# A change to a kernel

A Trainium2 kernel in raw Bass. Each change is traced through the code before it is run; then its result is given, and at the end why.

## The inputs

From the reference program:

~~~python
kernel_name = 'mk_sandwich_d1_jaxref_r8_98fb61'
~~~

The reference program's inputs, by name, type and shape:

~~~text
L0_attn_x: float32 [1, 2048, 128]
L0_attn_W_hg: float32 [256, 128]
L0_attn_W_out: float32 [128, 128]
L0_ffn_wqkv: float32 [2, 128, 1536]
L0_ffn_q_scale: float32 [2, 64]
L0_ffn_k_scale: float32 [2, 64]
L0_ffn_wo: float32 [2, 512, 128]
L0_ffn_ln_g: float32 [2, 128]
L0_ffn_ln_b: float32 [2, 128]
L0_ffn_w1: float32 [2, 128, 682]
L0_ffn_b1: float32 [2, 682]
L0_ffn_w2: float32 [2, 341, 128]
L0_ffn_b2: float32 [2, 128]
~~~

## The kernel

This version passes the check below. Parts that the changes do not touch are left out, as marked.

~~~python
from contextlib import ExitStack
import numpy as np
import concourse.bass as bass
from concourse import mybir
F32 = mybir.dt.float32
F32R = mybir.dt.float32r
BF16 = mybir.dt.bfloat16
I32 = mybir.dt.int32
ALU = mybir.AluOpType
ACT = mybir.ActivationFunctionType
AX = mybir.AxisListType
P = 128
DIM = 128
N = 2048
HEADS, DH, WINDOW = 8, 64, 64
INNER = HEADS * DH
PAIRS = HEADS // 2
HID = int(DIM * 4 * 2 / 3)
DEPTH = 2
TILES = N // P
GT = 4
GROUPS = TILES // GT
GTOK = GT * P
LAST = DEPTH * GROUPS
# ... lines 25 to 41 left out
    both = lambda a, b: np.concatenate([a, b], axis=1)
# ... lines 43 to 45 left out
def constant_block():
# ... lines 47 to 49 left out
    first = band & (c >= WINDOW)
    m = lambda ok: np.where(ok, 0.0, MASKED)
    return np.concatenate([np.eye(P), m(band), m(first)], axis=1).astype(np.float32)
def sandwich_kernel(nc, x, w_hg_t, w_out_t, wqkv, wo, ln_g, ln_b, w1, b1, w2, b2,
                    tables, head_scales, consts, out):
    ctx = ExitStack()
    with ctx:
        def sb(name, shape, dt=F32):
# ... lines 58 to 70 stand in the diff
        mask_bf = [sb(f"mask_bf{i}", [P, GT * P], BF16) for i in range(2)]
        zeros = sb("zeros", [P, P])
# ... lines 73 to 75 left out
        wqkv_raw = [sb(f"wqkv_raw{l}", [P, 3 * INNER]) for l in range(DEPTH)]
        wqkv_hi = [sb(f"wqkv_hi{l}", [P, 3 * INNER], F32R) for l in range(DEPTH)]
        w1_raw = [sb(f"w1_raw{l}", [P, 2 * HID]) for l in range(DEPTH)]
        w1_hi = [sb(f"w1_hi{l}", [P, 2 * HID], F32R) for l in range(DEPTH)]
        wqkv_lo = [sb(f"wqkv_lo{l}", [P, 3 * INNER], F32R) for l in range(DEPTH)]
        w1_lo = [sb(f"w1_lo{l}", [P, 2 * HID], F32R) for l in range(DEPTH)]
        wo_sb = [sb(f"wo_sb{l}", [P, 4, DIM]) for l in range(DEPTH)]
        w2_sb = [sb(f"w2_sb{l}", [P, 3, DIM]) for l in range(DEPTH)]
        lngb = [sb(f"lngb{l}", [P, 2]) for l in range(DEPTH)]
        b1_sb = [sb(f"b1_sb{l}", [P, 6]) for l in range(DEPTH)]
# ... lines 86 to 91 stand in the diff
        sig_gate = sb("sig_gate", [P, GTOK])
        sig_hidden = sb("sig_hidden", [P, GTOK])
# ... lines 94 to 101 stand in the diff
        ss = sb("ss", [P, 2 * HEADS])
        rn = sb("rn", [P, 2 * HEADS + GT])
        nw_x, nw_t = sb("nw_x", [P, TILES + GT]), sb("nw_t", [P, TILES + GT])
        floored = sb("floored", [P, 2 * HEADS + GT])
        minus_half = sb("minus_half", [P, 2 * HEADS])
        eps = sb("eps", [P, TILES])
        mix_floored = sb("mix_floored", [P, TILES + GT])
        dev = sb("dev", [P, TILES + GT])
# ... lines 110 to 134 left out
        shift = sb("shift", [P, TILES])
        bank = [ctx.enter_context(nc.psum_tensor(f"bank{i}", [P, 512], F32)) for i in range(4)]
        upper = ctx.enter_context(nc.psum_tensor("upper", [P, 4, 512], F32))
        bank += [upper[:, i, :] for i in range(4)]
        mix_out = upper
# ... lines 140 to 142 left out
        misc_bank = bank[7]
# ... lines 144 to 146 left out
        ht_bank, h2t_bank = bank[3], bank[4]
        y_bank = bank[3]
        init_done = sem("init_done")
        consts_in, w_mix_in, w_ffn_in = sem("consts_in"), sem("w_mix_in"), sem("w_ffn_in")
# ... lines 151 to 170 stand in the diff
        q_done, k_done, v_done = sem("q_done"), sem("k_done"), sem("v_done")
        q_rot, k_rot, squared, rn_ready = sem("q_rot"), sem("k_rot"), sem("squared"), sem("rn_ready")
# ... lines 173 to 180 left out
        wo_done, xa_ready = sem("wo_done"), sem("xa_ready")
        h2_in, carry_in, h2_ready = sem("h2_in"), sem("carry_in"), sem("h2_ready")
        h2t_done, h2t_saved, h2_split = sem("h2t_done"), sem("h2t_saved"), sem("h2_split")
# ... lines 184 to 190 stand in the diff
        block = ctx.enter_context(nc.Block())
        def need(eng, s, value):
            if isinstance(value, int) and value <= 0:
                return
            eng.wait_ge(s, value)
            if eng.engine == mybir.EngineType.SP and not isinstance(value, int):
                settle(eng)
        def settle(eng):
            eng.sem_inc(settled[eng.engine.name], 1)
# ... lines 200 to 210 left out
        def passes(eng, body, steps=None):
# ... lines 212 to 225 left out
        class Steps:
            def __init__(self, eng, s):
                self.eng, self.sem, self.base, self.n = eng, s, 0, 0
            def mark(self, ins):
                ins.then_inc(self.sem, 1)
                self.n += 1
            def catch_up(self):
                self.eng.wait_ge(self.sem, self.base + self.n)
            def link(self, ins):
                self.mark(ins)
                self.catch_up()
# ... lines 237 to 246 left out
        PIECES = 5
        @block.sync
        def _(sp):
            for g in range(GROUPS):
                sp.dma_start(x_in[:, GT * g:GT * g + GT, :], by_group(x)[g]).then_inc(x_in_done[g], 16)
# ... lines 252 to 254 left out
            for l in range(DEPTH):
                sp.dma_start(wqkv_raw[l][:, :], wqkv[l]).then_inc(w_big_in[l], 16)
                sp.dma_start(w1_raw[l][:, :], w1[l]).then_inc(w_big_in[l], 16)
            sp.dma_start(tab_raw[:, :, :], tables[0]).then_inc(tab_in, 16)
            sp.dma_start(head_scale[:, :], head_scales[0:1].broadcast_to([P, TABW])).then_inc(tab_in, 16)
            for l in range(DEPTH):
                sp.dma_start(wo_sb[l][:, :, :], wo[l].rearrange("(c p) d -> p c d", p=P)).then_inc(w_ffn_in, 16)
                sp.dma_start(w2_sb[l][:, 0:2, :], w2[l][0:256].rearrange("(c p) d -> p c d", p=P)).then_inc(w_ffn_in, 16)
                sp.dma_start(w2_sb[l][0:TAIL, 2, :], w2[l][256:HID]).then_inc(w_ffn_in, 16)
# ... lines 264 to 266 left out
                for part in range(2):
                    for c, (c0, cn) in enumerate(CHUNKS):
# ... lines 269 to 291 stand in the diff
                sp.dma_start(h2[0:1, :, 64:128], x_attn[P - 1:P, 0:GT, 64:128]).then_inc(h2_in, 16)
                sp.dma_start(h2[:, :, 0:64], x_attn[:, 1:GT + 1, 0:64]).then_inc(h2_in, 16)
                sp.dma_start(h2[1:113, :, 64:128], x_attn[0:112, 1:GT + 1, 64:128]).then_inc(h2_in, 16)
                sp.dma_start(h2[113:128, :, 64:128], x_attn[112:127, 1:GT + 1, 64:128]).then_inc(h2_in, 16)
            def load_carry(F):
                need(sp, h2_in, 64 * (F + 1))
                ends = isinstance(F, int) and F % GROUPS == GROUPS - 1
# ... lines 299 to 343 stand in the diff
                        sp.dma_start(v_mid[cur.slot][0:64, :], v_tok[(cur.slot - 1) % GT][64:128, :]).then_inc(v_mid_in[cur.slot], 16)
                        sp.dma_start(v_mid[cur.slot][64:128, :], v_tok[cur.slot][0:64, :]).then_inc(v_mid_in[cur.slot], 16)
                    if ffn:
# ... lines 347 to 361 stand in the diff
            pool.memset(k_t[:, :, 0:WINDOW], 0.0).then_inc(k_carried, 1)
            pool.memset(v_tok[GT - 1][:, :], 0.0).then_inc(init_done, 1)
# ... lines 364 to 368 left out
            pool.tensor_tensor(w_hg_lo[:, :], w_hg_raw[:, :], w_hg_hi[:, :].bitcast(F32), ALU.subtract).then_inc(w_mix_split, 1)
            def low_part(l, n, done):
# ... lines 371 to 381 stand in the diff
                pool.tensor_tensor(group_tiles(x_in, g), group_tiles(x_in, g), group_tiles(normed, g), ALU.add).then_inc(x1_ready, 1)
            def scale_table(G, j):
                pool.wait_ge(tab_in, 32 * (G + 1))
                pool.tensor_tensor(tab[:, j, :], tab_raw[:, j, :], head_scale[:, :], ALU.mult).then_inc(tab_ready, 1)
# ... lines 386 to 401 stand in the diff
                pool.tensor_scalar(floored[:, 0:2 * HEADS], ss[:, :], NORM_FLOOR, None, ALU.max).then_inc(ss_floored, 1)
                pool.wait_ge(ss_floored, t + 1)
                pool.tensor_tensor(rn[:, 0:2 * HEADS], floored[:, 0:2 * HEADS], minus_half[:, :], ALU.pow).then_inc(rn_ready, 1)
            def deviation_roots(n, variance_in, floored_in, done):
                pool.wait_ge(variance_in, n)
                pool.tensor_tensor(floored[:, 2 * HEADS:], mean_var[:, 0:GT, 1], eps[:, 0:GT], ALU.add).then_inc(floored_in, 1)
                pool.wait_ge(floored_in, n)
                pool.tensor_tensor(rn[:, 2 * HEADS:], floored[:, 2 * HEADS:], minus_half[:, 0:GT], ALU.pow).then_inc(done, 1)
            pool.wait_ge(init_done, 5)
            def body(G, layer):
                number = isinstance(G, int)
                for j in range(GT):
                    cur = At(G, j, 0, layer)
                    t = cur.t
                    if cur.valid:
# ... lines 417 to 419 left out
                        pool.tensor_tensor(rot[cur.par][:, :, 0:32], rot_cos[:, :, 0:32], rot_sin[:, :, 32:64], ALU.add).then_inc(rot_added, 1)
                        pool.tensor_tensor(rot[cur.par][:, :, 32:64], rot_cos[:, :, 32:64], rot_sin[:, :, 0:32], ALU.add).then_inc(rot_added, 1)
# ... lines 422 to 427 left out
                    if j == 3 and (G > GROUPS if number else layer == DEPTH - 1):
                        deviation_roots(G - GROUPS, y_var, y_floored, y_dev)
                    if cur.valid:
                        pool.wait_ge(rn_ready, t + 1)
                        pool.wait_ge(rot_added, 2 * (t + 1))
                        pool.tensor_tensor(rot[cur.par][:, :, :], rot[cur.par][:, :, :],
# ... lines 434 to 450 stand in the diff
                        settle(pool)
                        if cur.first:
                            pool.memset(k_t[:, :, 0:WINDOW], 0.0).then_inc(k_carried, 1)
                        else:
                            pool.tensor_copy(k_t[:, :, 0:WINDOW], k_t[:, :, GTOK:GTOK + WINDOW]).then_inc(k_carried, 1)
                    if j == 3 and (G > GROUPS if number else layer == DEPTH - 1):
                        g = G - 1 - GROUPS
                        pool.wait_ge(y_normed, g + 1)
                        pool.tensor_tensor(y_out[:, :, :], y_out[:, :, :], group_tiles(x_in, g), ALU.add).then_inc(out_ready, 1)
# ... lines 460 to 462 left out
        def _(pe):
# ... lines 464 to 474 left out
            def mixer_project(g):
# ... lines 476 to 478 left out
                for n, b in enumerate((q_bank, k_bank)):
                    cols = slice(n * P, (n + 1) * P)
# ... lines 481 to 497 left out
                mixer_out(g)
# ... lines 499 to 509 stand in the diff
                for half, (b, ready) in enumerate(((qt_bank, qt_done), (kt_bank, kt_done))):
                    for p in range(PAIRS):
                        h = half * HEADS + 2 * p
                        last = pe.transpose(b[:, p * P:(p + 1) * P], rot[a.par][:, h:h + 2, :].rearrange("p h d -> p (h d)"), ident)
# ... lines 514 to 520 left out
            def project_qkv(a):
                pe.wait_ge(ht_hi, a.group + 1)
                pe.wait_ge(ht_lo, a.group + 1)
# ... lines 524 to 565 left out
            def mix_values(a):
# ... lines 567 to 571 left out
                for h in range(HEADS):
                    head = 2 * (h % PAIRS) + h // PAIRS
                    cols = slice(head * DH, (head + 1) * DH)
# ... lines 575 to 583 left out
            def feed_forward(F, layer, t_now):
                taken = min(t_now, DEPTH * TILES) if isinstance(F, int) else t_now
                pe.wait_ge(h2t_saved, 2 * F + 1)
                for c, (c0, cn) in enumerate(CHUNKS):
# ... lines 588 to 591 left out
                    if c == 2:
                        pe.wait_ge(ot_saved, min(t_now - 3, DEPTH * TILES) if isinstance(F, int) else t_now - 3)
                        pe.wait_ge(xa_ready, min(t_now - 4, DEPTH * TILES) if isinstance(F, int) else t_now - 4)
                        pe.wait_ge(o_ready, min(t_now - 2, DEPTH * TILES) if isinstance(F, int) else t_now - 2)
# ... lines 596 to 600 left out
                for c, (c0, cn) in enumerate(CHUNKS):
                    pe.wait_ge(gated_done, 3 * F + c + 1)
                    for k in range(GT):
                        rows = cn + 1 if c == 2 else cn
                        last = pe.matmul(y_bank[:, k * P:(k + 1) * P], gated[0:rows, c, k * P:(k + 1) * P],
# ... lines 606 to 608 left out
            pe.wait_ge(init_done, 5)
# ... lines 610 to 620 stand in the diff
                    cur, prev, mid, done, after = (At(G, j, back, layer) for back in range(5))
                    ffn = j == 2 and not (number and G < 1)
                    if cur.valid:
                        project_qkv(cur)
                    if after.valid:
                        project_out(after)
                    if mid.valid:
# ... lines 628 to 634 stand in the diff
                        transpose_qk(prev)
                    if done.valid:
                        transpose_o(done)
                    if mid.valid:
                        mix_values(mid)
                    if prev.valid:
                        pe.wait_ge(q_saved, prev.t + 1)
                        pe.wait_ge(k_saved, prev.t + 1)
                    if j == 0 and not (number and not 0 <= G < LAST - 1):
# ... lines 644 to 649 stand in the diff
                        feed_forward(G - 1, (G - 1) // GROUPS if number else layer, cur.t + 1 if not number
                                     else min(cur.t + 1, DEPTH * TILES + 4))
            passes(pe, body)
        @block.scalar
        def _(act):
            act.wait_ge(w_mix_in, 32)
            act.copy(w_hg_hi[:, :], w_hg_raw[:, :]).then_inc(w_mix_high, 1)
            def high_parts(l):
                act.wait_ge(w_big_in[l], 32)
                act.copy(wqkv_hi[l][:, :], wqkv_raw[l][:, :]).then_inc(w_high, 1)
                act.copy(w1_hi[l][:, :], w1_raw[l][:, :]).then_inc(w_high, 1)
# ... lines 661 to 664 left out
            def mixer_gates(g):
                act.wait_ge(hg_done, 2 * g + 2)
                need(act, scan_done, g)
# ... lines 668 to 682 stand in the diff
                                          bias=shift[:, t:t + 1], scale=dev[:, t:t + 1])
                last.then_inc(xf_ready, 1)
            def constants():
                act.wait_ge(consts_in, 16)
                act.copy(ident_bf[:, :], ident).then_inc(const_bf, 1)
                for n, m in enumerate(mask_bf):
                    src = const[:, (n + 1) * P:(n + 2) * P]
                    act.copy(m[:, :].rearrange("p (h k) -> p h k", h=GT),
                             src.unsqueeze(1).broadcast_to([P, GT, P])).then_inc(const_bf, 1)
# ... lines 692 to 704 left out
            def save_inputs(G):
                act.wait_ge(ht_done, G + 1)
# ... lines 707 to 709 left out
            def exponentials(a, half):
# ... lines 711 to 714 left out
                for h in range(4 * half, 4 * half + 4):
                    last = act.activation(probs[:, h, :], s_bank[half][:, (h % 4) * P:(h % 4 + 1) * P], ACT.Exp,
                                          bias=neg_max[a.par][:, h:h + 1], accum_out=row_sum[a.par][:, h:h + 1])
                last.then_inc(exp_done, 1)
            def body(G, layer):
                number = isinstance(G, int)
                for j in range(GT):
                    cur, prev, mid, done = (At(G, j, back, layer) for back in range(4))
# ... lines 723 to 725 left out
                    if cur.valid:
                        act.wait_ge(v_done, cur.t + 1)
                        need(act, pv_done, cur.t - 3)
                        if not (number and cur.t < GT):
                            moved = At(G, j, 3, layer)
                            act.wait_ge(v_mid_in[moved.slot], 32 * (moved.group + 1))
                        act.copy(v_tok[cur.slot][:, :], v_bank[:, :]).then_inc(v_saved, 1)
                        need(act, ss_ready, cur.t)
                        for n, (b, read) in enumerate(((q_bank, q_rot), (k_bank, k_rot))):
                            act.wait_ge(read, 2 * (cur.t + 1))
# ... lines 736 to 743 stand in the diff
                        need(act, pv_done, mid.t)
# ... lines 745 to 748 left out
                    if prev.valid:
# ... lines 750 to 753 left out
                        if prev.slot == GT - 1:
# ... lines 755 to 760 stand in the diff
                        act.copy(o_t[:, :, :], misc_bank[:, :].rearrange("p (c t) -> p c t", c=4)).then_inc(ot_saved, 1)
                    if j == 0 and not (number and not 0 <= G < LAST - 1):
                        save_inputs(G + 1)
                    if j == 2 and not (number and G < 1):
                        F = G - 1
                        l = F // GROUPS if number else layer
                        act.wait_ge(h2t_done, F + 1)
# ... lines 768 to 770 left out
                        for c, (c0, cn) in enumerate(CHUNKS):
                            act.wait_ge(up_done, 3 * F + c + 1)
                            act.activation(gelu_g[0:cn, c, :], up_bank[c][1][0:cn, :], ACT.Gelu,
                                           bias=b1_sb[l][0:cn, 3 + c:4 + c]).then_inc(gelu_done, 1)
            passes(act, body)
        @block.vector
        def _(dve):
            steps = Steps(dve, dve_chain)
            link = steps.link
# ... lines 780 to 802 left out
            def group_stats(g, src):
                for k in range(GT):
                    last = dve.bn_stats(stats[:, GT * g + k, :], src(k))
                return last
            def inverse_deviations(g0, g1):
                cols = slice(GT * g0, GT * g1)
# ... lines 809 to 816 left out
            def group_shift(g0, g1):
                cols = slice(GT * g0, GT * g1)
                dve.scalar_tensor_tensor(shift[:, cols], mean_var[:, cols, 0], -1.0, dev[:, cols],
                                         ALU.mult, ALU.mult).then_inc(shift_ready, 1)
# ... lines 821 to 841 left out
            tile_of = lambda g: lambda k: x_in[:, GT * g + k, :]
# ... lines 843 to 859 left out
            spare = GROUPS
            def group_variances(g0, g1, done):
                for t in range(GT * g0, GT * g1):
                    last = dve.bn_aggr(mean_var[:, t, :], stats[:, t, :])
                last.then_inc(done, 1)
# ... lines 865 to 869 left out
            dve.wait_ge(mix_dev, 1)
# ... lines 871 to 874 left out
            dve.wait_ge(x1_ready, 1)
# ... lines 876 to 880 left out
            dve.wait_ge(x_dev, 1)
            for k in range(GT):
                t = GT * spare + k
                last = dve.tensor_scalar(normed[:, k, :], x_in[:, k, :], mean_var[:, t, 0:1], dev[:, t:t + 1],
                                         ALU.subtract, ALU.mult)
            last.then_inc(xf_ready, 1)
# ... lines 887 to 889 left out
            steps.mark(group_stats(2, out_of(2)))
# ... lines 891 to 896 stand in the diff
                dve.tensor_tensor(act_t_lo[:, :], ht_bank[:, :], act_t_hi[:, :].bitcast(F32), ALU.subtract).then_inc(ht_lo, 1)
            split_inputs(0)
            def rotate(a):
                dve.wait_ge(tab_ready, a.t + 1)
                need(dve, rot_added, 2 * a.t)
                for n, (b, ready, done) in enumerate(((q_bank, q_done, q_rot), (k_bank, k_done, k_rot))):
                    dve.wait_ge(ready, a.t + 1)
                    src = b[:, :].rearrange("p (h d) -> p h d", h=HEADS)
                    for m, dst in enumerate((rot_cos, rot_sin)):
                        table = tab[:, a.slot, (2 * n + m) * DH:(2 * n + m + 1) * DH]
                        dve.tensor_tensor(dst[:, n * HEADS:(n + 1) * HEADS, :], src,
                                          table.unsqueeze(1).broadcast_to([P, HEADS, DH]), ALU.mult).then_inc(done, 1)
            def sum_squares(a):
                dve.wait_ge(squared, 2 * (a.t + 1))
                need(dve, ss_floored, a.t)
                dve.tensor_reduce(ss[:, :], sq[:, :].rearrange("p (h d) -> p h d", h=2 * HEADS), AX.X, ALU.add).then_inc(ss_ready, 1)
            def variances(src, done):
# ... lines 914 to 920 left out
                last.then_inc(done, 1)
            def normalise_tiles(dst, src, ready, n):
                dve.wait_ge(ready, n)
                for k in range(GT):
                    col = 2 * HEADS + k
                    last = dve.tensor_scalar(dst[:, k, :], src[:, k, :], mean_var[:, k, 0:1], rn[:, col:col + 1],
                                             ALU.subtract, ALU.mult)
                return last
            def save_probs(a):
                dve.wait_ge(pt_done, 2 * a.t + 2)
                need(dve, pv_done, a.t)
# ... lines 932 to 943 stand in the diff
                src = s_bank[half][:, :].rearrange("p (h k) -> p h k", h=4)
                dve.tensor_reduce(neg_max[a.par][:, 4 * half:4 * half + 4], src, AX.X, ALU.max, negate=True).then_inc(max_ready, 1)
            def invert_sums(a):
                dve.wait_ge(exp_done, 2 * a.t + 2)
                steps.mark(dve.reciprocal(inv_sum[:, :], row_sum[a.par][:, :]))
            def divide_o(a):
# ... lines 950 to 954 left out
                dve.tensor_tensor(split(o_tok[:, :]), split(o_bank[:, :]), inverse, ALU.mult).then_inc(o_ready, 1)
            def split_h2(F):
                dve.wait_ge(h2t_saved, 2 * (F + 1))
                dve.tensor_tensor(h2_lo[:, :], h2_t[:, :], h2_hi[:, :].bitcast(F32), ALU.subtract).then_inc(h2_split, 1)
            def gate(F, layer, c, cn):
                dve.wait_ge(gelu_done, 3 * F + c + 1)
                dve.scalar_tensor_tensor(gated[0:cn, c, :], up_bank[c][0][0:cn, :], b1_sb[layer][0:cn, c:c + 1],
                                         gelu_g[0:cn, c, :], ALU.add, ALU.mult).then_inc(gated_done, 1)
            def place_early(G):
                if not (isinstance(G, int) and G >= LAST):
                    dve.wait_ge(xa_ready, GT * G + 2)
# ... lines 966 to 973 stand in the diff
                dve.wait_ge(carry_in, 16 * (F + 1))
                place_early(F + 1)
                if layer == 0:
                    dve.nop().then_inc(y_ready, 1)
            def body(G, layer):
                number = isinstance(G, int)
                for j in range(GT):
                    cur, prev, mid, done, after = (At(G, j, back, layer) for back in range(5))
# ... lines 982 to 987 left out
                    if done.valid and j != 3:
                        divide_o(done)
                    if mid.valid and j != 3:
                        row_max(mid, 1)
                    if cur.valid:
                        rotate(cur)
# ... lines 994 to 1007 stand in the diff
                    if ffn:
# ... lines 1009 to 1020 stand in the diff
                    if ffn:
                        split_h2(G - 1)
                    if j == 2:
                        if mid.valid:
                            invert_sums(mid)
                            divide_o(mid)
                        for half in range(2):
# ... lines 1028 to 1038 stand in the diff
                            gate(G - 1, l, c, cn)
                        finish_group(G - 1, l)
                    elif j == 2 and number and G == 0:
# ... lines 1042 to 1066 left out
~~~

## The check

Each version is built for the chip and then run in the instruction-level simulator with its race detector on. The run must end, and the outputs must be finite and agree with the reference within bounds. A version can fail by a data race, a semaphore race, a deadlock, NaN or inf, wrong values, a read of memory that it has not written, or a refusal by the build. The simulator fills memory that was never written with NaN and refuses most reads of bytes that still belong to an earlier tile.

## Change 1, to the kernel above

~~~diff
--- before.py
+++ after.py
@@ -58,13 +58,13 @@
             return ctx.enter_context(nc.sbuf_tensor(name, shape, dt))
         def sem(name):
             return ctx.enter_context(nc.semaphore(name))
-        group_in = nc.dram_tensor("group_in", (LAST, 1 + GTOK, DIM), F32, kind="Internal").ap()
-        def tiles_of(ap):
-            return ap.rearrange("(k p) d -> p k d", p=P)
         def group_tiles(ap, g):
             return ap[:, GT * g:GT * g + GT, :] if isinstance(g, int) else ap[:, bass.ds(GT * g, GT), :]
         def by_group(ap):
             return ap.rearrange("(g k p) d -> g p k d", k=GT, p=P)
+        def stream_tile(t, layer):
+            n = t - TILES * layer
+            return stream[:, n, :] if isinstance(n, int) else stream[:, bass.ds(n, 1), :].rearrange("p k d -> p (k d)")
         const = sb("const", [P, 3 * P])
         ident = const[:, 0:P]
         ident_bf = sb("ident_bf", [P, P], BF16)
@@ -86,6 +86,7 @@
         head_scale = sb("head_scale", [P, TABW])
         x_in = sb("x_in", [P, TILES, DIM])
         normed = sb("normed", [P, TILES, DIM])
+        stream = normed
         act_t_hi = sb("act_t_hi", [P, GTOK], F32R)
         act_t_lo = sb("act_t_lo", [P, GTOK], F32R)
         coef_a = sb("coef_a", [P, GTOK])
@@ -94,8 +95,7 @@
         value_b = sb("value_b", [P, GTOK])
         scan_h = sb("scan_h", [P, GTOK])
         scan_carry = sb("scan_carry", [P, 1])
-        h_tok = sb("h_tok", [P, GT, DIM])
-        x_res = sb("x_res", [P, GT, DIM])
+        h_tok = sb("h_tok", [P, GT + 1, DIM])
         tab_raw = sb("tab_raw", [P, GT, TABW])
         tab = sb("tab", [P, GT, TABW])
         sq = sb("sq", [P, 2 * INNER])
@@ -151,20 +151,18 @@
         x_in_done = [sem(f"x_in_done{g}") for g in range(GROUPS)]
         hidden_read, x1_ready = sem("hidden_read"), sem("x1_ready")
         w_big_in = [sem(f"w_big_in{l}") for l in range(DEPTH)]
-        low_split = sem("low_split")
+        low_split, mix_used = sem("low_split"), sem("mix_used")
         mix_var, mix_dev, x_var, x_dev, mix_floor = sem("mix_var"), sem("mix_dev"), sem("x_var"), sem("x_dev"), sem("mix_floor")
         const_bf, w_mix_split, w_split = sem("const_bf"), sem("w_mix_split"), sem("w_split")
-        zero_row, zeros_ready = sem("zero_row"), sem("zeros_ready")
+        zeros_ready = sem("zeros_ready")
         w_mix_high, w_high = sem("w_mix_high"), sem("w_high")
         xn_ready, xnt_done, xnt_hi, xnt_lo = sem("xn_ready"), sem("xnt_done"), sem("xnt_hi"), sem("xnt_lo")
         hg_done, sig_done, scan_done = sem("hg_done"), sem("sig_done"), sem("scan_done")
         mixed, k_carried = sem("mixed"), sem("k_carried")
         mix_act, shift_ready = sem("mix_act"), sem("shift_ready")
         early_moved = sem("early_moved")
-        xf_ready, xf_stored = sem("xf_ready"), sem("xf_stored")
+        xf_ready = sem("xf_ready")
         h_in, tab_in = sem("h_in"), sem("tab_in")
-        h_first_in, x_res_first = sem("h_first_in"), sem("x_res_first")
-        res_in = [sem(f"res_in{i}") for i in range(GT)]
         v_mid_in = [sem(f"v_mid_in{i}") for i in range(GT)]
         tab_ready = sem("tab_ready")
         ht_done, ht_hi, ht_lo = sem("ht_done"), sem("ht_hi"), sem("ht_lo")
@@ -184,7 +182,7 @@
         up_done, gelu_done, gated_done = sem("up_done"), sem("gelu_done"), sem("gated_done")
         down_done, y_read, y_ready = sem("down_done"), sem("y_read"), sem("y_ready")
         out_ready, stored = sem("out_ready"), sem("stored")
-        FIRST_LAYER = 32 * GROUPS
+        OUT_BASE = 16
         y_normed = sem("y_normed")
         dve_chain = sem("dve_chain")
         settled = {e.name: sem(f"settled_{e.name}") for e in (mybir.EngineType.SP, mybir.EngineType.DVE, mybir.EngineType.Pool, mybir.EngineType.PE)}
@@ -269,23 +267,27 @@
                         src = b1[l][part * HID + c0:part * HID + c0 + cn].rearrange("(p a) -> p a", a=1)
                         sp.dma_start(b1_sb[l][0:cn, 3 * part + c:3 * part + c + 1], src).then_inc(w_ffn_in, 16)
             sp.wait_ge(zeros_ready, 1)
-            sp.dma_start(group_in[0, 0:1, :], zeros[0:1, :]).then_inc(zero_row, 16)
-            sp.dma_start(group_in[GROUPS, 0:1, :], zeros[0:1, :]).then_inc(stored, 16)
-            sp.dma_start(h_tok[0:1, 0, 64:128], zeros[0:1, 64:128]).then_inc(h_first_in, 16)
-            sp.wait_ge(zero_row, 16)
-            sp.wait_ge(stored, 16)
-            def load_group(G):
+            sp.sem_inc(stored, OUT_BASE)
+            def load_group(G, layer):
+                if isinstance(G, int):
+                    layer = G // GROUPS
+                if layer == 0:
+                    sp.wait_ge(xf_ready, G + 1 if isinstance(G, int) else GROUPS)
+                else:
+                    sp.wait_ge(y_ready, G + 1 - GROUPS if isinstance(G, int) else GROUPS)
                 need(sp, ht_done, G)
-                sp.dma_start(h_tok[:, :, 0:64], tiles_of(group_in[G, 1:1 + GTOK, 0:64])).then_inc(h_in, 16)
-                sp.dma_start(h_tok[:, :, 64:128], tiles_of(group_in[G, 0:GTOK, 64:128])).then_inc(h_in, 16)
+                n, first = GT * (G - GROUPS * layer), isinstance(G, int) and G % GROUPS == 0
+                if first:
+                    sp.dma_start(h_tok[:, 1:, :], stream[:, n:n + GT, :]).then_inc(h_in, 16)
+                elif isinstance(G, int):
+                    sp.dma_start(h_tok[:, :, :], stream[:, n - 1:n + GT, :]).then_inc(h_in, 16)
+                else:
+                    sp.dma_start(h_tok[:, :, :], stream[:, bass.ds(n - 1, GT + 1), :]).then_inc(h_in, 16)
             def load_tables(G):
                 need(sp, tab_ready, GT * G)
                 sp.dma_start(tab_raw[:, :, :], tables[G]).then_inc(tab_in, 16)
                 sp.dma_start(head_scale[:, :], head_scales[G:G + 1].broadcast_to([P, TABW]) if isinstance(G, int)
                              else head_scales[bass.ds(G, 1), :].broadcast_to([P, TABW])).then_inc(tab_in, 16)
-            def load_residual(G, j):
-                need(sp, xa_ready, GT * (G - 1) + j + 1)
-                sp.dma_start(x_res[:, j, :], group_in[G, 1 + j * P:1 + (j + 1) * P, :]).then_inc(res_in[j], 16)
             def load_h2(F):
                 need(sp, xa_ready, GT * F + GT)
                 need(sp, early_moved, F + 1)
@@ -299,45 +301,20 @@
                 last = zeros[P - 1:P, 64:128] if ends else x_attn[P - 1:P, GT, 64:128]
                 sp.dma_start(x_attn[P - 1:P, 0, 64:128], last).then_inc(carry_in, 16)
             def store(F, layer):
-                if layer == 0:
-                    need(sp, y_ready, F + 1)
-                    sp.dma_start(tiles_of(group_in[F + GROUPS, 1:1 + GTOK, :]), y[:, :, :]).then_inc(stored, 16)
-                    if not (isinstance(F, int) and F == GROUPS - 1):
-                        sp.dma_start(group_in[F + GROUPS + 1, 0:1, :], y[P - 1:P, GT - 1, :]).then_inc(stored, 16)
-                else:
+                if layer == DEPTH - 1:
                     need(sp, out_ready, F - GROUPS + 1)
                     sp.dma_start(by_group(out)[F - GROUPS], y_out[:, :, :]).then_inc(stored, 16)
                 need(sp, carry_in, 16 * (F + 1))
-            def store_mixed(g):
-                sp.dma_start(tiles_of(group_in[g, 1:1 + GTOK, :]), group_tiles(normed, g)).then_inc(xf_stored, 16)
-                if not (isinstance(g, int) and g == GROUPS - 1):
-                    src = normed[P - 1:P, GT * g + GT - 1, :]
-                    sp.dma_start(group_in[g + 1, 0:1, :], src).then_inc(xf_stored, 16)
-            sp.wait_ge(xf_ready, 1)
-            sp.dma_start(h_tok[1:113, :, 64:128], normed[0:112, 0:GT, 64:128]).then_inc(h_first_in, 16)
-            sp.dma_start(h_tok[113:128, :, 64:128], normed[112:127, 0:GT, 64:128]).then_inc(h_first_in, 16)
-            sp.dma_start(h_tok[0:1, 1:GT, 64:128], normed[P - 1:P, 0:GT - 1, 64:128]).then_inc(h_first_in, 16)
-            sp.dma_start(h_tok[:, :, 0:64], normed[:, 0:GT, 0:64]).then_inc(h_first_in, 16)
-            store_mixed(0)
-            sp.dma_start(x_res[:, :, :], normed[:, 0:GT, :]).then_inc(x_res_first, 16)
             def body(G, layer):
                 number = isinstance(G, int)
                 for j in range(GT):
                     cur = At(G, j, 0, layer)
                     if j == 0 and not (number and not 0 <= G < LAST - 1):
                         load_tables(G + 1)
-                        if layer == 0 or (number and G <= GROUPS):
-                            need(sp, stored, 16 + 32 * (G - 1))
-                        else:
-                            sp.wait_ge(stored, FIRST_LAYER)
-                        if number and G == 0:
-                            sp.wait_ge(xf_stored, 16 * 4)
-                        load_group(G + 1)
+                        load_group(G + 1, layer)
                     ffn = j == 0 and not (number and G < 1)
                     if ffn:
                         load_h2(G - 1)
-                    if cur.valid and not (number and cur.t < GT):
-                        load_residual(cur.group, cur.slot)
                     if cur.valid:
                         need(sp, pv_done, cur.t - 3)
                         need(sp, v_saved, cur.t + 1)
@@ -347,15 +324,10 @@
                         load_carry(G - 1)
                         if number and G == LAST:
                             store(LAST - 2, DEPTH - 1)
-                    if number and G <= 0 and cur.t in (2, 3, 4):
-                        sp.wait_ge(xf_ready, cur.t)
-                        store_mixed(cur.t - 1)
-                if number and G == 0:
-                    sp.wait_ge(xf_stored, 16 * (2 * GROUPS - 1))
                 if not (number and (G < 1 or G == LAST - 1)):
                     store(G - 1, (G - 1) // GROUPS if number else layer)
             passes(sp, body)
-            sp.wait_ge(stored, FIRST_LAYER + 16 * GROUPS)
+            sp.wait_ge(stored, OUT_BASE + 16 * GROUPS)
         @block.gpsimd
         def _(pool):
             pool.memset(zeros[:, :], 0.0).then_inc(zeros_ready, 1)
@@ -371,11 +343,16 @@
                 pool.wait_ge(w_high, 2 * l + (1 if n < 3 else 2))
                 lo, raw, hi, cols = low_pieces(l)[n]
                 pool.tensor_tensor(lo[:, cols], raw[:, cols], hi[:, cols].bitcast(F32), ALU.subtract).then_inc(done, 1)
-            def mixer_roots(cols, variance_in, n, done):
+            def low_half(G):
+                pool.wait_ge(w_high, 4)
+                for lo, raw, hi, n in ((wqkv_lo[1], wqkv_raw[1], wqkv_hi[1], 3 * INNER // 2), (w1_lo[1], w1_raw[1], w1_hi[1], HID)):
+                    cols = bass.ds(G * n - n, n)
+                    pool.tensor_tensor(lo[:, cols], raw[:, cols], hi[:, cols].bitcast(F32), ALU.subtract).then_inc(w_split, 1)
+            def mixer_roots(cols, variance_in, n, done, floors):
                 count = cols.stop - cols.start
                 pool.wait_ge(variance_in, n)
                 pool.tensor_tensor(mix_floored[:, cols], mean_var[:, cols, 1], eps[:, 0:count], ALU.add).then_inc(mix_floor, 1)
-                pool.wait_ge(mix_floor, 2 * n - (1 if variance_in is mix_var else 0))
+                pool.wait_ge(mix_floor, floors)
                 pool.tensor_tensor(dev[:, cols], mix_floored[:, cols], minus_half[:, 0:count], ALU.pow).then_inc(done, 1)
             def add_mixed(g):
                 pool.wait_ge(mix_act, g + 1)
@@ -386,16 +363,19 @@
             first, spare, later = slice(0, GT), slice(TILES, TILES + GT), slice(GT, TILES)
             pool.wait_ge(scan_done, 1)
             low_part(0, 0, low_split)
-            mixer_roots(first, mix_var, 1, mix_dev)
+            mixer_roots(first, mix_var, 1, mix_dev, 1)
             add_mixed(0)
-            mixer_roots(spare, x_var, 1, x_dev)
+            scale_table(0, 0)
+            scale_table(0, 1)
+            mixer_roots(spare, x_var, 1, x_dev, 2)
             pool.wait_ge(scan_done, GROUPS)
-            scale_table(0, 0)
             low_part(0, 1, low_split)
             low_part(0, 2, low_split)
-            mixer_roots(later, mix_var, 2, mix_dev)
-            for j in range(1, GT):
-                scale_table(0, j)
+            mixer_roots(later, mix_var, 2, mix_dev, 3)
+            scale_table(0, 2)
+            scale_table(0, 3)
+            low_part(0, 3, low_split)
+            low_part(0, 4, low_split)
             def norm_roots(t):
                 pool.wait_ge(ss_ready, t + 1)
                 settle(pool)
@@ -434,17 +414,11 @@
                                            rn[:, 0:2 * HEADS].unsqueeze(2).broadcast_to([P, 2 * HEADS, DH]),
                                            ALU.mult).then_inc(rot_scaled, 1)
                     if number and G == -1 and cur.t == 0:
-                        for g in range(1, GROUPS):
-                            add_mixed(g)
-                    if number and G == -1 and cur.t == 1:
-                        mixer_roots(later, x_var, 2, x_dev)
+                        mixer_roots(slice(GT, 2 * GT), x_var, 2, x_dev, 4)
                     if number and G == -1 and cur.t == 2:
-                        low_part(0, 3, low_split)
-                        low_part(0, 4, low_split)
-                    if number and G == 0:
-                        low_part(1, j, w_split)
-                        if j == GT - 1:
-                            low_part(1, GT, w_split)
+                        mixer_roots(slice(2 * GT, TILES), x_var, 3, x_dev, 5)
+                    if not number and layer == 0 and j == 2:
+                        low_half(G)
                     if cur.valid and cur.slot == 0 and not (number and G < 0):
                         pool.wait_ge(k_saved, t)
                         pool.wait_ge(s_done, 2 * (t - GT + 1))
@@ -499,11 +473,19 @@
             mixer_out(GROUPS - 1)
             def transpose_inputs(G):
                 if isinstance(G, int) and G == 0:
-                    pe.wait_ge(h_first_in, 16 * 5)
+                    pe.wait_ge(xf_ready, 1)
+                    tiles = [stream[:, k, :] for k in range(GT)]
                 else:
-                    pe.wait_ge(h_in, 32 * G)
-                for k in range(GT):
-                    last = pe.transpose(ht_bank[:, k * P:(k + 1) * P], h_tok[:, k, :], ident)
+                    pe.wait_ge(h_in, 16 * G)
+                    settle(pe)
+                    tiles = [h_tok[:, k + 1, :] for k in range(GT)]
+                before = zeros if isinstance(G, int) and G % GROUPS == 0 else h_tok[:, 0, :]
+                pe.matmul(ht_bank[64:128, 0:1], before[:, 64:128], ident[:, P - 1:P], start=True, stop=True)
+                for k, tile in enumerate(tiles):
+                    n = P if k < GT - 1 else P - 1
+                    pe.matmul(ht_bank[64:128, k * P + 1:k * P + 1 + n], tile[:, 64:128], ident[:, 0:n],
+                              start=True, stop=True)
+                    last = pe.transpose(ht_bank[0:64, k * P:(k + 1) * P], tile[:, 0:64], ident)
                 last.then_inc(ht_done, 1)
             def transpose_qk(a):
                 pe.wait_ge(rot_scaled, a.t + 1)
@@ -610,11 +592,12 @@
             pe.wait_ge(const_bf, 3)
             pe.wait_ge(w_ffn_in, W_IN)
             pe.wait_ge(low_split, 3)
+            pe.wait_ge(zeros_ready, 1)
             transpose_inputs(0)
             def body(G, layer):
                 number = isinstance(G, int)
                 if number and G == GROUPS - 1:
-                    pe.wait_ge(w_split, PIECES)
+                    pe.wait_ge(w_split, 4)
                 if number and G == 0:
                     pe.wait_ge(low_split, PIECES)
                 for j in range(GT):
@@ -628,7 +611,7 @@
                         transpose_probs(mid, 0)
                         transpose_probs(mid, 1)
                     if number and G == -1 and j == 2:
-                        pe.wait_ge(mix_act, GROUPS)
+                        pe.wait_ge(mix_act, 1)
                     if prev.valid:
                         if j == 3:
                             pe.wait_ge(y_read, G + 1)
@@ -644,6 +627,8 @@
                         transpose_inputs(G + 1)
                     if ffn:
                         transpose_h2(G - 1)
+                    if number and G == -1 and j == 2:
+                        pe.wait_ge(mix_used, GROUPS - 1)
                     if prev.valid:
                         scores(prev)
                     if ffn:
@@ -668,15 +653,21 @@
                 act.activation(sig_hidden[:, :], q_bank[:, :], ACT.Sigmoid).then_inc(sig_done, 1)
                 act.activation(sig_gate[:, :], k_bank[:, :], ACT.Sigmoid).then_inc(sig_done, 1)
                 act.activation(coef_a[:, :], k_bank[:, :], ACT.Sigmoid, scale=-1.0).then_inc(sig_done, 1)
+            def shift_inputs(g):
+                act.wait_ge(shift_ready, 2)
+                for k in range(GT):
+                    t = GT * g + k
+                    last = act.activation(x_in[:, t, :], x_in[:, t, :], ACT.Identity, bias=shift[:, t:t + 1])
+                last.then_inc(mix_act, 1)
             def mixer_normalise(g):
-                act.wait_ge(shift_ready, 1 if g == 0 else 2)
+                act.wait_ge(shift_ready, 1)
                 for k in range(GT):
                     t = GT * g + k
                     last = act.activation(normed[:, t, :], mix_out[:, g, k * P:(k + 1) * P], ACT.Identity,
                                           bias=shift[:, t:t + 1], scale=dev[:, t:t + 1])
                 last.then_inc(mix_act, 1)
             def input_normalise(g):
-                act.wait_ge(shift_ready, 3)
+                act.wait_ge(shift_ready, 3 if g == 1 else 4)
                 for k in range(GT):
                     t = GT * g + k
                     last = act.activation(normed[:, t, :], x_in[:, t, :], ACT.Identity,
@@ -736,8 +727,8 @@
                             act.activation(sq[:, n * INNER:(n + 1) * INNER], b[:, :], ACT.Square).then_inc(squared, 1)
                     if number and G == -1 and cur.t == 0:
                         for g in range(1, GROUPS):
-                            mixer_normalise(g)
-                    if number and G <= 0 and cur.t in (2, 3, 4):
+                            shift_inputs(g)
+                    if number and G == 0 and cur.t in (3, 4):
                         input_normalise(cur.t - 1)
                     if mid.valid:
                         act.wait_ge(pt_done, 2 * mid.t + 1)
@@ -755,6 +746,8 @@
                             act.wait_ge(k_carried, prev.group + 1)
                         act.copy(k_t[:, :, WINDOW + prev.slot * P:WINDOW + (prev.slot + 1) * P],
                                  kt_bank[:, :].rearrange("p (c t) -> p c t", c=PAIRS)).then_inc(k_saved, 1)
+                    if number and G == -1 and cur.t == 1:
+                        input_normalise(1)
                     if done.valid:
                         act.wait_ge(ot_done, done.t + 1)
                         need(act, wo_done, done.t)
@@ -891,6 +884,16 @@
             dve.wait_ge(mixed, GROUPS)
             link(group_stats(3, out_of(3)))
             group_variances(1, GROUPS, mix_var)
+            def add_mixed(g):
+                dve.wait_ge(mix_act, g + 1)
+                for k in range(GT):
+                    t = GT * g + k
+                    last = dve.scalar_tensor_tensor(x_in[:, t, :], mix_out[:, g, k * P:(k + 1) * P], dev[:, t:t + 1], x_in[:, t, :],
+                                                    ALU.mult, ALU.add)
+                    if k < GT - 1:
+                        steps.mark(last)
+                dve.sem_inc(mix_used, 1)
+                return last
             def split_inputs(G):
                 dve.wait_ge(ht_hi, G + 1)
                 need(dve, v_done, GT * G)
@@ -932,12 +935,10 @@
                 dve.tensor_copy(probs_t[:, 4:8, :], pt_bank[1][:, :].rearrange("p (h t) -> p h t", h=4)).then_inc(pt_saved1, 1)
             def add_residual(a):
                 dve.wait_ge(wo_done, a.t + 1)
-                if isinstance(a.t, int) and a.t < GT:
-                    dve.wait_ge(x_res_first, 16)
-                else:
-                    dve.wait_ge(res_in[a.slot], 16 * a.group)
+                if a.layer == 0:
+                    dve.wait_ge(xf_ready, a.group + 1 if isinstance(a.t, int) else GROUPS)
                 dst = x_early[:, a.slot, :] if a.slot < 2 else x_attn[:, a.slot + 1, :]
-                dve.tensor_tensor(dst, misc_bank[:, 0:DIM], x_res[:, a.slot, :], ALU.add).then_inc(xa_ready, 1)
+                dve.tensor_tensor(dst, misc_bank[:, 0:DIM], stream_tile(a.t, a.layer), ALU.add).then_inc(xa_ready, 1)
             def row_max(a, half):
                 dve.wait_ge(s_done, 2 * a.t + 1 + half)
                 need(dve, exp_done, 2 * (a.t - 1))
@@ -966,8 +967,10 @@
                     dve.tensor_copy(x_attn[:, 1:3, :], x_early[:, :, :]).then_inc(early_moved, 1)
             def finish_group(F, layer):
                 dve.wait_ge(down_done, F + 1)
-                dve.wait_ge(stored, 16 + 32 * F if layer == 0 else FIRST_LAYER)
-                add = dve.tensor_tensor(y[:, :, :], y_bank[:, :].rearrange("p (k d) -> p k d", k=GT),
+                if layer == 0:
+                    dve.wait_ge(ht_done, F + 2)
+                    settle(dve)
+                add = dve.tensor_tensor(group_tiles(stream, F) if layer == 0 else y[:, :, :], y_bank[:, :].rearrange("p (k d) -> p k d", k=GT),
                                         x_attn[:, 1:GT + 1, :], ALU.add)
                 add.then_inc(y_read, 1)
                 dve.wait_ge(y_read, F + 2)
@@ -994,14 +997,18 @@
                     if number and G == -1 and cur.t == 0:
                         dve.wait_ge(mix_dev, 2)
                         group_shift(1, GROUPS)
-                    if number and G == -1 and cur.t == 2:
-                        dve.wait_ge(x_dev, 2)
-                        group_shift(1, GROUPS)
+                    if number and G == -1 and cur.t == 1:
+                        link(add_mixed(1))
+                        link(group_stats(1, tile_of(1)))
+                        group_variances(1, 2, x_var)
+                    if number and G == 0 and cur.t == 3:
+                        dve.wait_ge(x_dev, 3)
+                        group_shift(2, GROUPS)
                     if after.valid:
                         add_residual(after)
                     if j == 0 and number and G == LAST:
                         variances(y, y_var)
-                        dve.wait_ge(stored, FIRST_LAYER + 16 * (LAST - 2 - GROUPS))
+                        dve.wait_ge(stored, OUT_BASE + 16 * (LAST - 2 - GROUPS))
                         normalise_tiles(y_out, y, y_dev, LAST - 1 - GROUPS).then_inc(y_normed, 1)
                     if mid.valid and j != 1:
                         save_probs(mid)
@@ -1009,12 +1016,19 @@
                         normalise_tiles(h2, h2, h2_dev, G).then_inc(h2_ready, 1)
                     if cur.valid:
                         sum_squares(cur)
+                    if number and G == -1 and cur.t == 1:
+                        add_mixed(2)
+                        link(add_mixed(3))
+                    if number and G == -1 and cur.t == 2:
+                        group_stats(2, tile_of(2))
+                        link(group_stats(3, tile_of(3)))
+                        group_variances(2, GROUPS, x_var)
                     if norm:
                         dve.wait_ge(h2_in, 64 * G)
                         variances(h2, h2_var)
                     if final:
                         variances(y, y_var)
-                        need(dve, stored, FIRST_LAYER + 16 * (G - 1 - GROUPS))
+                        need(dve, stored, OUT_BASE + 16 * (G - 1 - GROUPS))
                         normalise_tiles(y_out, y, y_dev, G - GROUPS).then_inc(y_normed, 1)
                     if j == 0 and not (number and not 0 <= G < LAST - 1):
                         split_inputs(G + 1)
@@ -1028,11 +1042,8 @@
                             if prev.valid:
                                 row_max(prev, half)
                         if number and G == -1:
-                            for g in range(1, GROUPS):
-                                dve.wait_ge(x1_ready, g + 1)
-                                last = group_stats(g, tile_of(g))
-                            link(last)
-                            group_variances(1, GROUPS, x_var)
+                            dve.wait_ge(x_dev, 2)
+                            group_shift(1, 2)
                     if ffn:
                         l = (G - 1) // GROUPS if number else layer
                         for c, (c0, cn) in enumerate(CHUNKS):
~~~

### Trace

1. The hunks, in order.
   - Setup: the DRAM staging `group_in` and `x_res` go. `stream = normed` becomes the residual stream, and `h_tok` grows to GT+1 tiles.
   - Semaphores: `mix_used` is new. `zero_row`, `xf_stored`, `h_first_in`, `x_res_first` and `res_in` go. `OUT_BASE = 16` replaces `FIRST_LAYER`.
   - SP: `load_group(G, layer)` is one DMA from `stream`, gated by `xf_ready` or `y_ready`. Layer-0 stores, `load_residual` and `store_mixed` go.
   - Pool: `low_half` splits layer-1 weights in the dynamic passes, `mixer_roots` takes an explicit floor count, the x roots become three calls, and `scale_table` calls move.
   - PE: `transpose_inputs` makes the token shift with identity matmuls. The wait for `mix_act` GROUPS becomes 1, and a wait for `mix_used` 3 stands before `scores(prev)`.
   - ACT: `shift_inputs` changes `x_in` in place. `input_normalise` moves.
   - DVE: `add_mixed` reads `mix_out`; variances and shifts are split; `add_residual` reads `stream`; `finish_group` writes `stream` in layer 0.

2. Schedule numbering. The conditions `G == -1 and cur.t == 0`, `G == -1 and cur.t == 2` and `G == 0 and cur.t in (3, 4)` fit t = 4G + j + 3. So t=0 is at G=-1, j=1; t=1 is at j=2; t=2 is at j=3; t=3 is at G=0, j=0. `At` and `passes` are in left-out lines, so whether `a.layer` exists cannot be read here. Dynamic G is taken as 1, 2 and 5, 6, since bodies test for the numbers 3, 4, 7 and 8.

3. Does `load_group` read finished data? Group 1 waits `xf_ready` 2: DVE's spare normalise gives 1 and ACT's `input_normalise(1)` gives 2. Dynamic groups 2 and 3 wait 4, which `input_normalise(2)` and `(3)` supply at G=0. Group 4 waits `y_ready` 1, group 5 waits 2, and groups 6 and 7 wait 4. Those come from `finish_group(0..3)` at G=1..4. For group 5, n=4, and tile 3 belongs to finished group 0. `h_in` rises 16 per group, matching `16 * G`. The old readers of `h_tok` are held by `need(sp, ht_done, G)`.

4. Can the in-place write in `finish_group(F)` hit a live reader? The next load reads tile 4F+3, and `dve.wait_ge(ht_done, F + 2)` follows that load through PE. For F=3 this needs the group-4 transpose at G=3, which needs only `y_ready` 1. The residual reads of group F end on DVE at G=F+1, j=0, ahead of the write at j=2. The load is closed by the `ht_done` line, the residual reads by DVE's `h2_in` wait at j=1, since `load_h2` waits for `xa_ready` first.

5. Token shift. `ht_bank[64:128, 0:1]` takes row 127 of `before`; each tile's columns 64:128 then go one column right, with n = 128, 128, 128, 127, so columns 1..511 are filled exactly. Partitions 0:64 come from the transposes. Every matmul starts a group and none accumulates, so the cleared bits cost nothing. Groups 0 and 4 use `zeros`, so `h_tok[:, 0, :]` is not read then. Output partition 64 is a legal column start.

6. Pool counts. `mix_floor` is awaited at 1, 2, 3, 4, 5 in issue order. `x_var` gives 1 (spare), 2 (group 1), 3 (groups 2 and 3). `low_half` covers columns 0..767 and 768..1535, then 0..340 and 341..681, giving `w_split` 4, as awaited at G=3.

7. Deadlock around G=-1. Pool stops at `x_var` 2 after rotating t=0. DVE at j=2 runs `rotate(1)`, which needs `rot_added` 2 and `tab_ready` 2, both already issued, then `add_mixed(1)`. ACT gave `mix_act` 2..4 at t=0 after `shift_ready` 2. DVE issues `add_mixed(2)` and `(3)` before `row_max(prev, half)`, so PE's `mix_used` 3 can be met. ACT saves k before `input_normalise(1)`. No cycle appears.

8. Values. `x_in` becomes x − mean·dev, then adds mix·dev, which is the normalised mix plus x. `dev`, `shift` and `mean_var` columns 4:8 are rewritten only after `link(add_mixed(1))`; columns 8:16 only after `link(add_mixed(3))`. Statistics read `x_in` after those links.

9. Does `mix_used` protect the PSUM banks? `mix_out = upper`, so groups 1, 2, 3 are banks 5, 6, 7. Formerly PE waited for `mix_act` GROUPS, and `last.then_inc(mix_act, 1)` sat on the ACT instruction that read the bank. Now ACT's `mix_act` 2..4 only mean that `x_in` was shifted; the bank readers are DVE's `scalar_tensor_tensor`. Their signal is `dve.sem_inc(mix_used, 1)`, a separate instruction, put before the caller links the last one.

10. What does that increment prove? The Trainium skill's PSUM page says a semaphore instruction is executed by the sequencer, which waits only for earlier instructions to be dispatched, so its increment can fire while the engine still works. It asks for the increment on the producing instruction itself. By hand: `link(add_mixed(1))` does wait for completion, so bank 5 is safe. `add_mixed(2)` marks k=0, 1, 2 and leaves k=3 with no increment. `sum_squares(1)` came before and catches nothing up. `add_mixed(3)` starts with `wait_ge(mix_act, 4)`, already met by ACT, issues four more, then increments to 3. The `catch_up` of `link(add_mixed(3))` comes after the increment.

11. Who writes next? PE, after `pe.wait_ge(mix_used, GROUPS - 1)`, runs `scores(prev)` into `s_bank`. The `s_bank` line is left out. Banks 3 and 4 serve `ht_bank`, `y_bank` and `h2t_bank`, bank 7 is `misc_bank`, and q, k, v need three banks, so 5 and 6 are the likely scores. The placement of the new wait directly before `scores` agrees: scores reuse mixer banks. Could `q_saved` and `k_saved` order it instead? They come from ACT copies of t=0, which depend on no `add_mixed`. So DVE's reads of bank 6 (and 7, if scores touch it) are not ordered before PE's write.

12. Could DVE's in-order queue save it? That queue only issues DVE instructions in order; it does not make a sequencer increment a completion signal. Contrast `finish_group`, which waits on `y_read` before `dve.nop().then_inc(y_ready, 1)`. Here no such wait precedes the increment.

13. Weighing. Loads, in-place stream, shift matmuls, counts and values close on printed lines. The open one is PE's first scores overwriting a mixer bank that `add_mixed(2)` or `(3)` may still be reading, as `mix_used` is raised without completion. It is doubtful only if the simulator lets that increment follow the engine's work. The forecast is a data race on PSUM, met at the first scores.

Verdict before the run: it fails with a data race (chance of passing: 42 in 100).

### Result

The version failed with a data race.

~~~text
PsumBankConflict: PSUM bank conflict (core 0): PE WRITE(upper) and the earlier DVE READ(upper) both use PSUM bank 6, partitions 0-31, and nothing orders them: the earlier instruction is DVE instruction #163 and engine PE is only synchronized with DVE instructions through #154.
Prior Instruction I-5105 : DVE TensorScalarPtr out=[dt.float32@x_in_set+1408:[[2048, 128], [1, 128]]] in=[dt.float32@upper_set+1408:[[2048, 128], [1, 128]], dt.float32@dev_set+11:[[20, 128], [1, 1]], dt.float32@x_in_set+1408:[[2048, 128], [1, 128]]] op0=AluOpType.mult reverse0=False op1=AluOpType.add reverse1=False apply_transpose=False is_tensor_scalar_addr=False is_scalar_tensor_tensor=True is_tensor_tensor_scan=False negate_second_output=False 
Current Instruction I-1145 :  PE Matmult out=[dt.float32@upper_set+1024:[[2048, 64], [1, 512]]] in=[dt.bfloat16@mask_bf1_set+32768:[[512, 64], [1, 512]], dt.bfloat16@ident_bf_set+8256:[[128, 64], [1, 64]]] start_tensor_calc=True stop_tensor_calc=True tile_size=(64, 64) tile_position=(64, 0) 
~~~

## Trying a fix

Steps 10 and 11 found it: DVE #163 reads tile 11, `add_mixed(2)` k=3, in bank 6; PE, ordered only through #154, writes that bank. A repair must raise `mix_used` on completion; the bank's last reader carries it best, and DVE can wait on it too.

~~~diff
--- before.py
+++ after.py
@@ -893,6 +893,5 @@
                     if k < GT - 1:
                         steps.mark(last)
-                dve.sem_inc(mix_used, 1)
-                return last
+                last.then_inc(mix_used, 1)
             def split_inputs(G):
                 dve.wait_ge(ht_hi, G + 1)
@@ -999,5 +998,6 @@
                         group_shift(1, GROUPS)
                     if number and G == -1 and cur.t == 1:
-                        link(add_mixed(1))
+                        add_mixed(1)
+                        dve.wait_ge(mix_used, 1)
                         link(group_stats(1, tile_of(1)))
                         group_variances(1, 2, x_var)
@@ -1019,5 +1019,6 @@
                     if number and G == -1 and cur.t == 1:
                         add_mixed(2)
-                        link(add_mixed(3))
+                        add_mixed(3)
+                        dve.wait_ge(mix_used, GROUPS - 1)
                     if number and G == -1 and cur.t == 2:
                         group_stats(2, tile_of(2))
~~~

Each group's last bank read now raises `mix_used` itself, so PE's wait for 3 follows all twelve reads, and DVE's waits for 1 and 3 replace the two links before the statistics. The other marks stay and are caught up by the next link. No new cycle appears, since DVE waits only for its own work. The main risk is a second fault later, in the dynamic passes or the in-place stream, which this early stop hid. Chance of passing: 66 in 100.

The patched version passed the check.

The run confirms that raising `mix_used` on each group's last bank read, and awaiting it at 1 and 3, ends the conflict, and that no second fault shows in this check; the patched version was not run on a chip. The patch cures the fault and gives up no part of the change: DVE waited for its own adds at the same two places before. The three hunks passed together, so none is proven alone.

## Why change 1 failed

The rule is on the Trainium skill's PSUM page: a sequencer-only instruction waits for earlier ones to be dispatched, not completed. VectorE's queue is strict FIFO, so a signal on a group's last read covers the three before it.

The earlier kernel was protected by ACT's `last.then_inc(mix_act, 1)` on its bank reads, awaited at GROUPS. A chip is exposed too: by that page, overlapping accesses to one bank and quadrant raise `PSUM_COLLISION` and spoil data (not run).

The trace in hindsight. The forecast was right, with the right cause. Step 10 decided it: the semaphore instruction's increment "can fire while the engine still works", and the `catch_up` of `link(add_mixed(3))` "comes after the increment". Step 11 rested on the left-out `s_bank` line when it called banks 5 and 6 "the likely scores"; the message bears out a PE matmul write into bank 6 and says nothing of bank 5. Step 13's doubt, whether the checker takes the increment as following the engine's work, is settled: it does not. Step 2's dynamic trips also rested on left-out lines; the patched version passed with them as they are.

To carry over. When the last reader of a PSUM bank or of another buffer moves to another engine, check that the semaphore releasing it is raised by that reading instruction itself, by a later compute instruction of the same engine, or after a wait for its completion or an explicit drain, since a standalone `sem_inc` before any such wait or drain does not show that the reads have ended.
